# A change to a kernel

A Trainium2 kernel in raw Bass. Each change is traced through the code before it is run; then its result is given, and at the end why.

## The inputs

From the reference program:

~~~python
kernel_name = 'mk_adj_ffn_d1_adj_r2_4898e6'
~~~

The reference program's inputs, by name, type and shape:

~~~text
x: float32 [2048, 256]
adj: float32 [2048, 2048]
L0_gnn_W: float32 [512, 256]
L0_gnn_a_w: float32 [256]
L0_gnn_a_b: float32 []
L0_gnn_fc_w: float32 [256, 256]
L0_gnn_fc_b: float32 [256]
L0_ffn_Wg: float32 [256, 8]
L0_ffn_bg: float32 [8]
L0_ffn_W1: float32 [8, 256, 1024]
L0_ffn_b1: float32 [8, 1024]
L0_ffn_W2: float32 [8, 1024, 256]
L0_ffn_b2: float32 [8, 256]
~~~

## The kernel

This version passes the check below. Parts that the changes do not touch are left out, as marked.

~~~python
from contextlib import ExitStack
import concourse.bass as bass
from concourse import mybir
F32 = mybir.dt.float32
F32R = mybir.dt.float32r
I32 = mybir.dt.int32
ALU = mybir.AluOpType
ACT = mybir.ActivationFunctionType
AXIS = mybir.AxisListType.X
P = 128
SLOPE = 0.2
MASKED = -9000000000000000.0
LN_EPS = 1e-05
GATE_EPS = 0.01
BANK = 512
def graph_attention_experts(nc, x, adj, gnn_w, a_w, a_b, fc_w, fc_b, gate_w, gate_b, w1, b1, w2, b2, out):
    N, D = x.shape
    E, _, FF = w1.shape
    T = N // P
    DB = D // P
    FB = FF // P
    QUADS = N // BANK
    JQ = BANK // P
    TOPK = 2
    PAIRS = TOPK * N
    TILE = 2 * P
    SLOTS = (PAIRS - E) // P + E
    HALF = E - 1
    FULL = (SLOTS - HALF) // 2
    TILES = FULL + HALF
    TE = T * E
    NO_TOKEN = 2.0 * N
    HBANKS = FB // 2
    B2K = 32 + E
    FCK = 33
    EARLY_ROWS, LATE_ROWS = slice(0, T - 2), slice(T - 2, T)
    HOTS = 4
    WARM_START, WARM_CHOICE, WARM_RANK, WARM_GATHER = 38, 26, 22, 24
    CONSTS = 10
    assert D == 256 and N == 2048 and FB == 8 and TE == P and SLOTS == 2 * FULL + HALF
    ctx = ExitStack()
    with ctx:
        def sb(name, shape, dt=F32):
            return ctx.enter_context(nc.sbuf_tensor(name, shape, dt))
        def sem(name):
            return ctx.enter_context(nc.semaphore(name))
        ident = sb("ident", [P, P])
        ones = sb("ones", [P, P])
        below = sb("below", [P, P])
        same_expert = sb("same_expert", [P, E])
        earlier = sb("earlier", [P, T, E])
# ... lines 52 to 77 left out
        b2_parts = sb("b2_parts", [B2K, D], F32R)
        row_expert = sb("row_expert", [P, 1])
        b2_choice = sb("b2_choice", [B2K, TILES])
        b2_select = sb("b2_select", [B2K, P], F32R)
# ... lines 82 to 88 left out
        def at(name, offset, shape, dt=F32):
            return nc.alloc_sbuf_tensor_at(name, shape, dt, offset=base + offset)
        K = 1024
        w1_sb = at("w1_sb", 0, [P, E, DB, FF])
        LOW = E * DB * FF * 4
        w2_sb = at("w2_sb", LOW, [P, E, FB, D])
        A = LOW + E * FB * D * 4
        B, C, X, Z = A + 16 * K, A + 32 * K, A + 48 * K, A + 64 * K
# ... lines 97 to 108 left out
        def spare(name, shape, dt=F32):
            size = 4
            for n in shape[1:]:
                size *= n
            offset = early[0]
            early[0] = offset + (size + 31) // 32 * 32
            assert early[0] <= LOW
            return at(name, offset, shape, dt)
# ... lines 117 to 129 left out
        xn2_t = at("xn2_t", B, [P, DB, N])
        logits_t = at("logits_t", C, [E, N])
        rt = [X]
        def routing(name, shape, dt=F32):
            size = 4
            for n in shape[1:]:
                size *= n
            offset = rt[0]
            rt[0] = offset + (size + 31) // 32 * 32
            assert rt[0] <= Z
            return at(name, offset, shape, dt)
        logits = routing("logits", [P, T, E])
        gates = routing("gates", [P, T, E])
        gates2 = routing("gates2", [P, T, E])
        hots = routing("hots", [P, TOPK, T, E])
        cand = routing("cand", [P, T, E])
        chosen = routing("chosen", [P, T, E])
        picked = routing("picked", [P, TOPK, T, E])
        position = routing("position", [P, T, E])
        totals = routing("totals", [P, P])
        cmp = routing("cmp", [P, E, T])
        late = routing("late", [P, T, E])
        top = routing("top", [P, TOPK, T])
        top_id = routing("top_id", [P, TOPK, T])
        top_w = routing("top_w", [P, TOPK, T])
        norm = routing("norm", [P, T])
# ... lines 156 to 173 left out
        w2_hi = at("w2_hi", A, [P, FB, D], F32R)
        w2_lo = at("w2_lo", A + 8 * K, [P, FB, D], F32R)
        h_hi = at("h_hi", B, [P, FB, TILE], F32R)
        h_lo = at("h_lo", B + 8 * K, [P, FB, TILE], F32R)
        w1_hi = at("w1_hi", C, [P, DB, FF], F32R)
        w1_lo = at("w1_lo", C + 8 * K, [P, DB, FF], F32R)
        w1_full = at("w1_full", C, [P, DB, FF])
        xt_hi = at("xt_hi", X, [P, 2, DB, TILE], F32R)
        xt_lo = at("xt_lo", X + 4 * K, [P, 2, DB, TILE], F32R)
        xt_full = at("xt_full", X, [P, 2, DB, TILE])
        h_full = at("h_full", X + 8 * K, [P, 2, BANK])
        y_sb = at("y_sb", X + 12 * K, [P, 2, 2, D])
        x_rows = at("x_rows", Z, [P, 2, 2, D])
        bank = [ctx.enter_context(nc.psum_tensor(f"bank{i}", [P, BANK], F32)) for i in range(8)]
        turn_bank, attn_bank, wide_bank, value_bank = bank[0:4], bank[4:6], bank[6:8], bank[4:8]
        h_bank, y_bank, xt_bank = bank[0:4], bank[4:6], bank[6:8]
        xn2_dram = nc.dram_tensor("xn2_dram", [N, D], F32).ap()
# ... lines 191 to 197 left out
        xt_turned = sem("xt_turned"); xt_even = sem("xt_even"); xt_odd = sem("xt_odd")
# ... lines 199 to 208 left out
        logits_shifted = sem("logits_shifted"); weights_ready = sem("weights_ready")
# ... lines 210 to 212 left out
        b2_selected = sem("b2_selected"); routed_b1 = sem("routed_b1")
# ... lines 214 to 218 left out
        w2_hi_ready = sem("w2_hi_ready"); w2_lo_ready = sem("w2_lo_ready")
        h_psum = sem("h_psum"); h_full_ready = sem("h_full_ready")
# ... lines 221 to 227 left out
        w2_view = w2.rearrange("e (b p) d -> p e b d", p=P)
        XG = 4
        SMALL = 6
        LATE = 5
        def half_tile(t):
            return isinstance(t, int) and t >= FULL
        def done(t, full, half):
            return full * t if not isinstance(t, int) or t <= FULL else full * FULL + half * (t - FULL)
        def per_expert(ap, n=T):
            return ap.unsqueeze(2).to_broadcast([P, n, E])
        block = ctx.enter_context(nc.Block())
        @block.sync
        def _(sp):
# ... lines 241 to 243 left out
            sp.dma_start(gnn_ws[:, :, :], gnn_w.rearrange("(b p) f -> p b f", p=P)).then_inc(small_in, 16)
            sp.dma_start(aw_rows[:, :], a_w.unsqueeze(0).to_broadcast([P, D])).then_inc(small_in, 16)
            sp.dma_start(fc_ext[:, :, 0:D], fc_w.rearrange("(b p) f -> p b f", p=P)).then_inc(small_in, 16)
            sp.dma_start(ab_col[:, :], a_b.unsqueeze(0).to_broadcast([P, 1])).then_inc(small_in, 16)
            sp.wait_ge(bias_zero, 1)
            sp.dma_start(fcb_raw[0:1, :], fc_b.unsqueeze(0)).then_inc(small_in, 16)
            sp.dma_start(fcb_raw[32:33, :], fc_b.unsqueeze(0)).then_inc(small_in, 16)
            for t in range(2):
                sp.dma_start(adj_sb[:, t, :], adj_tiles[:, t, :]).then_inc(adj_in[t], 16)
# ... lines 253 to 256 left out
            sp.dma_start(gate_ws[:, :, :], gate_w.rearrange("(b p) e -> p b e", p=P)).then_inc(late_in, 16)
            sp.dma_start(gate_bs[:, :], gate_b.unsqueeze(0).to_broadcast([P, E])).then_inc(late_in, 16)
            def load_w1(t, e, half):
                sp.dma_start(w1_sb[:, e, half, :], w1_view[:, e, half, :]).then_inc(w1_in, 16)
# ... lines 261 to 288 left out
            def after(instruction):
                instruction.then_inc(pool_step, 1)
                steps[0] += 1
                pool.wait_ge(pool_step, steps[0])
# ... lines 293 to 316 left out
            def total(t):
                pool.wait_ge(probs_ready, 2 * t + 2)
                pool.tensor_tensor(row_sum[:, bass.ds(t, 1)], half_sums[:, bass.ds(t, 1), 0],
                                   half_sums[:, bass.ds(t, 1), 1], ALU.add).then_inc(sum_ready, 1)
            def leaky(t, par):
                pool.wait_ge(relu_ready, 3 * t + 1)
                pool.tensor_tensor(e_max[:, par:par + 1], z_max[:, par:par + 1],
                                   relu_max[:, par:par + 1], ALU.add).then_inc(e_max_ready, 1)
                pool.wait_ge(e_max_ready, t + 1)
                pool.tensor_tensor(neg_max[:, par:par + 1], e_max[:, par:par + 1], minus_one[:, :], ALU.mult)\
                    .then_inc(neg_max_ready, 1)
                for half in range(2):
                    cols = slice(half * N // 2, (half + 1) * N // 2)
                    pool.wait_ge(relu_ready, 3 * t + 2 + half)
                    pool.tensor_tensor(z[:, par, cols], z[:, par, cols], relu_part[:, cols], ALU.add)\
                        .then_inc(e_ready, 1)
# ... lines 333 to 354 left out
            def gather(t, par):
                n, col = (1, done(t, 2, 1)) if half_tile(t) else (2, 2 * t)
                pool.tensor_copy(gather_now[:, par, 0:n], gather_idx[:, bass.ds(col, n)]).then_inc(gather_cols, 1)
                pool.wait_ge(xn2_out, 16 * XG)
                pool.wait_ge(gather_cols, t + 1)
                pool.sem_inc(pool_passed, 1)
                for h in range(n):
                    pool.indirect_dma_start(
                        out=x_rows[:, par, h, :], out_offset=None, in_=xn2_dram,
                        in_offset=bass.IndirectOffsetOnAxis(ap=gather_now[:, par, h:h + 1], axis=0))\
                        .then_inc(rows_in[par], 16)
# ... lines 366 to 379 left out
            def step(t, par):
                if not isinstance(t, int) or t + 3 < TILES:
                    if not isinstance(t, int) or t + 3 >= 2:
                        pool.wait_ge(xt_psum, t + 2)
                    gather(t + 3, 1 - par)
                if not isinstance(t, int) or t >= 1:
                    add(t - 1, 1 - par)
# ... lines 387 to 397 left out
        def evict_turned(eng, stage, unit, copy, done, dst):
            g, b = unit // DB, unit % DB
            eng.wait_ge(xt_turned, stage * DB * QUADS + unit + 1)
            copy(dst[:, b, g * BANK:(g + 1) * BANK], turn_bank[unit % 4][:, :]).then_inc(done, 1)
        @block.scalar
        def _(act):
            def copy(dst, src):
                return act.activation(dst, src, ACT.Copy)
            def square_root(n, ts):
                act.wait_ge(ln_var, n)
                act.activation(spread[:, ts], newton[:, ts], ACT.Sqrt).then_inc(ln_std, 1)
            def preload(func, n):
                act.wait_ge(preloaded, n)
                act.activation(table_scratch[:, :], minus_one[:, :] if func == ACT.Exp else ones[:, 0:1], func)\
                    .then_inc(preloaded, 1)
            def normalise(t, dst, done):
                act.activation(dst[:, t, :], x_sb[:, t, :], ACT.Identity, scale=rstd[:, t:t + 1],
                               bias=centre[:, t:t + 1]).then_inc(done, 1)
            def relu_row(t, par):
                act.wait_ge(z_ready, t + 1)
                act.activation(relu_max[:, par:par + 1], z_max[:, par:par + 1], ACT.Relu,
                               scale=(1 - SLOPE) / SLOPE, bias=s1_pos[:, bass.ds(t, 1)]).then_inc(relu_ready, 1)
            def relu(t, par, half):
                cols = slice(half * N // 2, (half + 1) * N // 2)
                act.activation(relu_part[:, cols], z[:, par, cols], ACT.Relu, scale=(1 - SLOPE) / SLOPE,
                               bias=s1_pos[:, bass.ds(t, 1)]).then_inc(relu_ready, 1)
            def exponent(t, par, half):
                cols = slice(half * N // 2, (half + 1) * N // 2)
                act.wait_ge(e_ready, 2 * t + half + 1)
                if half == 0:
                    act.wait_ge(neg_max_ready, t + 1)
                if not isinstance(t, int) or t > 1:
                    act.wait_ge(turned, 4 * t + 2 * half - 6)
                act.activation(probs[:, par, cols], z[:, par, cols], ACT.Exp, bias=neg_max[:, par:par + 1],
                               accum_out=half_sums[:, bass.ds(t, 1), half]).then_inc(probs_ready, 1)
            def round_turned(t, q):
                act.wait_ge(turned, 4 * t + q + 1)
                copy(pt_hi[:, q, :], turn_bank[q][:, :]).then_inc(pt_hi_ready, 1)
# ... lines 436 to 468 left out
            def round_value(t):
                act.wait_ge(v_psum, t + 1)
                copy(v_hi[:, t, :], value_bank[t % 4][:, 0:D]).then_inc(v_hi_ready, 1)
# ... lines 472 to 504 left out
                attention(t, t % 2)
            square_root(2, EARLY_ROWS)
            attention(T - 1, 1)
            act.wait_ge(centre_ready, 2)
            for t in range(1, T - 2, 2):
                normalise(t, xn2, xn_odd)
            square_root(3, LATE_ROWS)
            evict_turned(act, 1, 0, copy, xt_even, xn2_t)
            evict_turned(act, 1, 1, copy, xt_odd, xn2_t)
            act.wait_ge(centre_ready, 3)
            normalise(T - 1, xn2, xn_odd)
            def gate_rows(g):
                act.wait_ge(gate_psum, g + 1)
                copy(logits_t[:, g * BANK:(g + 1) * BANK], wide_bank[g % 2][0:E, :]).then_inc(gate_ready, 1)
            for g in range(1, QUADS):
                evict_turned(act, 1, DB * g, copy, xt_even, xn2_t)
                gate_rows(g - 1)
            gate_rows(QUADS - 1)
            preload(ACT.Exp, 1)
            act.wait_ge(logits_shifted, 1)
            act.activation(gates2[:, :, :], logits[:, :, :], ACT.Exp).then_inc(exp_ready, 1)
            act.wait_ge(totals_psum, 1)
            copy(totals[:, :], wide_bank[0][:, 0:P]).then_inc(totals_ready, 1)
            act.wait_ge(b1_turned, 1)
            copy(b1_cols[:, :], wide_bank[1][:, 0:E * FB]).then_inc(b1_ready, 1)
            act.wait_ge(experts_known, 1)
            act.wait_ge(w1_in, 16 * DB * E)
            act.wait_ge(b1_ready, 1)
            def expert_of(t):
                return act.value_load(tile_expert[0:1, bass.ds(t, 1)], min_val=0, max_val=E - 1)
            def round_w1(t, c, e):
                cols = slice(c * FF // 2, (c + 1) * FF // 2)
                if half_tile(t - 1):
                    act.wait_ge(h_psum, done(t - 1, 4, 2) + c + 1)
                elif not isinstance(t, int) or t > 0:
                    act.wait_ge(h_psum, 4 * t + 2 * c - 2)
                dst = w1_full if half_tile(t) else w1_hi
                copy(dst[:, :, cols].unsqueeze(1), w1_sb[:, bass.ds(e, 1), :, cols]).then_inc(w1_hi_ready, 1)
            def round_w2(t, c, e):
                rows = slice(c * FB // 2, (c + 1) * FB // 2)
                if half_tile(t - 1):
                    act.wait_ge(h_used, done(t - 1, 4, 2) + c + 1)
                elif not isinstance(t, int) or t > 0:
                    act.wait_ge(h_used, 4 * t + 2 * c - 2)
                copy(w2_hi[:, rows, :].unsqueeze(1), w2_sb[:, bass.ds(e, 1), rows, :]).then_inc(w2_hi_ready, 1)
            def round_x(t, par):
                n = P if half_tile(t) else TILE
                act.wait_ge(xt_psum, t + 1)
                if not isinstance(t, int) or t > 1:
                    act.wait_ge(h_psum, done(t - 1, 4, 2))
                dst = xt_full if half_tile(t) else xt_hi
                copy(dst[:, par, :, 0:n], xt_bank[par][:, 0:DB * n].rearrange("p (b n) -> p b n", b=DB))\
                    .then_inc(x_hi_ready, 1)
            def bias_relu(t, b, e):
                k, n, m = (2 * (t % 2) + b, P, 4) if half_tile(t) else (b, TILE, 2)
                banks_before = done(t, 4, 2) + b
                act.wait_ge(h_psum, banks_before + 1)
                if not isinstance(t, int) or banks_before >= 2:
                    act.wait_ge(h_lo_ready, banks_before - 1)
                for i in range(m):
                    act.activation(h_full[:, b % 2, i * n:(i + 1) * n], h_bank[k][:, i * n:(i + 1) * n],
                                   ACT.Relu, bias=b1_cols[:, bass.ds(e * FB + m * b + i, 1)])\
                        .then_inc(h_full_ready, 1)
            def weigh(t, par):
                n, col = (1, done(t, 2, 1)) if half_tile(t) else (2, 2 * t)
                act.wait_ge(h_used, done(t + 1, 4, 2))
                if not isinstance(t, int) or t > 1:
                    act.wait_ge(added, done(t - 1, 32, 16))
                for h in range(n):
                    act.activation(y_sb[:, par, h, :], y_bank[par if half_tile(t) else h][:, 0:D], ACT.Copy,
                                   scale=slot_weight[:, bass.ds(col + h, 1)]).then_inc(y_ready, 1)
            e_first = expert_of(0)
            round_w1(0, 0, e_first)
            round_w1(0, 1, e_first)
            act.wait_ge(slots_psum, 1)
            copy(slots_t[:, :], attn_bank[0][0:2 * SLOTS, 0:P]).then_inc(slots_ready, 1)
            def step(t, par):
                static = isinstance(t, int)
                if not static or t >= 1:
                    weigh(t - 1, 1 - par)
                if not static or 0 <= t < TILES:
                    if static and t == 0:
                        act.wait_ge(w2_in, 16 * E)
                    e = expert_of(t)
                    round_w2(t, 0, e)
                    round_w2(t, 1, e)
                hidden = not static or 0 <= t + 1 < TILES
                ahead = not static or t + 2 < TILES
                e_next = expert_of(t + 1) if hidden else None
                split_w1 = ahead and not (static and t == -2)
                x_first = static and t == -1
                e_ahead = expert_of(t + 2) if split_w1 else None
                if x_first:
                    round_x(t + 2, par)
                if hidden:
                    bias_relu(t + 1, 0, e_next)
                if split_w1:
                    round_w1(t + 2, 0, e_ahead)
                if hidden:
                    bias_relu(t + 1, 1, e_next)
                if split_w1:
                    round_w1(t + 2, 1, e_ahead)
                if ahead and not x_first:
                    round_x(t + 2, par)
                if hidden and not half_tile(t + 1):
                    bias_relu(t + 1, 2, e_next)
                    bias_relu(t + 1, 3, e_next)
# ... lines 612 to 620 left out
        def _(vec):
            steps = [0]
            def after(instruction):
                instruction.then_inc(route, 1)
                steps[0] += 1
                vec.wait_ge(route, steps[0])
            def count(instruction):
                instruction.then_inc(route, 1)
                steps[0] += 1
            def row_moments(stage, ts):
                for t in range(T)[ts]:
                    vec.wait_ge(ln_step, stage * T + t + 1)
                    vec.bn_aggr(moments[:, t, :], stats[:, t, :]).then_inc(ln_done, 1)
                vec.wait_ge(ln_done, stage * T + ts.stop)
                vec.tensor_scalar(newton[:, ts], moments[:, ts, 1], LN_EPS, None, ALU.add).then_inc(ln_var, 1)
            def inverse_root(n, ts):
                vec.wait_ge(ln_std, n)
                after(vec.reciprocal(rstd[:, ts], spread[:, ts]))
                after(vec.tensor_tensor(spread[:, ts], rstd[:, ts], rstd[:, ts], ALU.mult))
                after(vec.tensor_tensor(spread[:, ts], spread[:, ts], newton[:, ts], ALU.mult))
                after(vec.tensor_scalar(spread[:, ts], spread[:, ts], -0.5, 1.5, ALU.mult, ALU.add))
                after(vec.tensor_tensor(rstd[:, ts], rstd[:, ts], spread[:, ts], ALU.mult))
                vec.scalar_tensor_tensor(centre[:, ts], moments[:, ts, 0], -1.0, rstd[:, ts], ALU.mult, ALU.mult)\
                    .then_inc(centre_ready, 1)
            def normalise(t, dst):
                vec.tensor_scalar(dst[:, t, :], x_sb[:, t, :], moments[:, t, 0:1], rstd[:, t:t + 1],
                                  ALU.subtract, ALU.mult).then_inc(xn_even, 1)
            def statistics(t):
                vec.bn_stats(stats[:, bass.ds(t, 1), :], x_sb[:, bass.ds(t, 1), :]).then_inc(ln_step, 1)
# ... lines 650 to 674 left out
            def mask(t, par, turn):
                vec.wait_ge(adj_in[par], 16 * turn + 16)
                vec.tensor_scalar(adj_sb[:, par, :], adj_sb[:, par, :], 0.0, MASKED, ALU.is_le, ALU.mult)\
                    .then_inc(mask_ready, 1)
            def masked(t):
                vec.wait_ge(mask_ready, t + 1)
                if not isinstance(t, int) or t > 1:
                    vec.wait_ge(probs_ready, 2 * t - 2)
            def spread_s2(t, par):
                vec.tensor_tensor_reduce(z[:, par, :], adj_sb[:, par, :], s2_rows[:, :], 1.0, -3.0e38,
                                         ALU.add, ALU.max, z_max[:, par:par + 1]).then_inc(z_ready, 1)
            def rest_turned(t, q):
                vec.wait_ge(pt_hi_ready, 4 * t + q + 1)
                vec.tensor_tensor(pt_lo[:, q, :], turn_bank[q][:, :], pt_hi[:, q, :].bitcast(F32), ALU.subtract)\
                    .then_inc(pt_lo_ready, 1)
            def finish_rows(t, par):
                vec.wait_ge(sum_ready, t + 1)
                vec.reciprocal(row_rcp[:, bass.ds(t, 1)], row_sum[:, bass.ds(t, 1)]).then_inc(rcp_ready, 1)
                vec.wait_ge(attn_psum, t + 1)
                vec.wait_ge(rcp_ready, t + 1)
                vec.scalar_tensor_tensor(x_sb[:, bass.ds(t, 1), :], attn_bank[par][:, 0:D].unsqueeze(1),
                                         row_rcp[:, bass.ds(t, 1)], x_sb[:, bass.ds(t, 1), :],
                                         ALU.mult, ALU.add).then_inc(x1_ready, 1)
# ... lines 698 to 720 left out
            def rest_value(t):
                vec.wait_ge(v_hi_ready, t + 1)
                vec.tensor_scalar(s1_pos[:, t:t + 1], value_bank[t % 4][:, D:D + 1], ab_col[:, :], 1 - SLOPE,
                                  ALU.add, ALU.mult).then_inc(s1_ready, 1)
                vec.tensor_tensor(v_lo[:, t, :], value_bank[t % 4][:, 0:D], v_hi[:, t, :].bitcast(F32),
                                  ALU.subtract).then_inc(v_ready, 1)
# ... lines 727 to 768 left out
            for t in range(0, T - 2, 2):
                normalise(t, xn2)
            vec.wait_ge(x1_ready, T - 1)
            statistics(T - 2)
            finish_rows(T - 1, 1)
            vec.wait_ge(x1_ready, T)
            statistics(T - 1)
            row_moments(1, LATE_ROWS)
# ... lines 777 to 779 left out
            for unit in range(3, DB * QUADS, 2):
                evict_turned(vec, 1, unit, vec.tensor_copy, xt_odd, xn2_t)
            def grid(ap, axis):
                return ap.unsqueeze(axis).to_broadcast([P, T, E])
            vec.wait_ge(out_init, 16 * XG)
            vec.wait_ge(logits_psum, 1)
            after(vec.tensor_tensor(logits[:, :, :], attn_bank[0][:, 0:TE].rearrange("p (t e) -> p t e", e=E),
                                    grid(gate_bs[:, :], 1), ALU.add))
            after(vec.tensor_reduce(norm[:, :], logits[:, :, :], AXIS, ALU.max))
            vec.tensor_tensor(logits[:, :, :], logits[:, :, :], grid(norm[:, :], 2), ALU.subtract)\
                .then_inc(logits_shifted, 1)
            vec.wait_ge(exp_ready, 1)
            after(vec.tensor_reduce(norm[:, :], gates2[:, :, :], AXIS, ALU.add))
            after(vec.reciprocal(norm[:, :], norm[:, :]))
            after(vec.tensor_tensor(gates[:, :, :], gates2[:, :, :], grid(norm[:, :], 2), ALU.mult))
            def choose(k, src, hot):
                after(vec.tensor_reduce(top[:, k, :], src, AXIS, ALU.max))
                after(vec.tensor_tensor(cand[:, :, :], src, grid(top[:, k, :], 2), ALU.is_equal))
                after(vec.tensor_tensor(cand[:, :, :], cand[:, :, :], grid(id_less[:, :], 1), ALU.mult))
                after(vec.tensor_reduce(top_id[:, k, :], cand[:, :, :], AXIS, ALU.min))
                after(vec.tensor_tensor(hot, grid(id_less[:, :], 1), grid(top_id[:, k, :], 2), ALU.is_equal))
            choose(0, gates[:, :, :], hots[:, 0, :, :])
            after(vec.scalar_tensor_tensor(gates2[:, :, :], hots[:, 0, :, :], -2.0, gates[:, :, :], ALU.mult, ALU.add))
            choose(1, gates2[:, :, :], hots[:, 1, :, :])
            vec.tensor_tensor(chosen[:, :, :], hots[:, 0, :, :], hots[:, 1, :, :], ALU.add).then_inc(chosen_ready, 1)
            after(vec.tensor_tensor(norm[:, :], top[:, 0, :], top[:, 1, :], ALU.add))
            after(vec.tensor_scalar(norm[:, :], norm[:, :], GATE_EPS, None, ALU.add))
            after(vec.reciprocal(norm[:, :], norm[:, :]))
            after(vec.tensor_tensor(top_w[:, :, :], top[:, :, :],
                                    norm[:, :].unsqueeze(1).to_broadcast([P, TOPK, T]), ALU.mult))
            vec.wait_ge(position_psum, 1)
            after(vec.tensor_tensor(cmp[:, :, :], attn_bank[1][:, TE:TE + E].unsqueeze(2).to_broadcast([P, E, T]),
                                    block_limits[:, :].unsqueeze(1).to_broadcast([P, E, T]), ALU.is_gt))
            count(vec.tensor_reduce(blocks_of[:, :], cmp[:, :, :], AXIS, ALU.add))
            after(vec.tensor_reduce(pairs_of[:, :], cmp[:, :, 1::2], AXIS, ALU.add))
# ... lines 815 to 845 left out
            def pairs(ap, n):
                return ap.rearrange("p k t -> p (k t)").unsqueeze(2).to_broadcast([P, kt, n])
# ... lines 848 to 862 left out
            def expert_of(t):
                return vec.value_load(tile_expert[0:1, bass.ds(t, 1)], min_val=0, max_val=E - 1)
            def rest_w1(t, c, e):
                cols = slice(c * FF // 2, (c + 1) * FF // 2)
                vec.wait_ge(w1_hi_ready, 2 * t + c + 1)
                vec.tensor_tensor(w1_lo[:, :, cols].unsqueeze(1), w1_sb[:, bass.ds(e, 1), :, cols],
                                  w1_hi[:, :, cols].bitcast(F32).unsqueeze(1), ALU.subtract).then_inc(w1_lo_ready, 1)
            e_first = expert_of(0)
            rest_w1(0, 0, e_first)
            vec.wait_ge(slots_turned, 1)
            slot_token = attn_bank[1][:, 0:SLOTS]
            vec.tensor_scalar(gather_idx[:, :], slot_token, -1.0, 0.0, ALU.add, ALU.max).then_inc(tables, 1)
            after(vec.tensor_scalar(slot_empty[:, :], slot_token, 0.0, NO_TOKEN, ALU.is_equal, ALU.mult))
            vec.scalar_tensor_tensor(add_idx[:, :], slot_token, -1.0, slot_empty[:, :], ALU.add, ALU.add)\
                .then_inc(tables, 1)
            vec.tensor_copy(slot_weight[:, :], attn_bank[1][:, SLOTS:2 * SLOTS]).then_inc(tables, 1)
            rest_w1(0, 1, e_first)
            def rest_w2(t, c, e):
                rows = slice(c * FB // 2, (c + 1) * FB // 2)
                vec.wait_ge(w2_hi_ready, 2 * t + c + 1)
                vec.tensor_tensor(w2_lo[:, rows, :].unsqueeze(1), w2_sb[:, bass.ds(e, 1), rows, :],
                                  w2_hi[:, rows, :].bitcast(F32).unsqueeze(1), ALU.subtract).then_inc(w2_lo_ready, 1)
            def rest_x(t, par):
                vec.wait_ge(x_hi_ready, t + 1)
                vec.tensor_tensor(xt_lo[:, par, :, :], xt_bank[par][:, :].rearrange("p (b n) -> p b n", b=DB),
                                  xt_hi[:, par, :, :].bitcast(F32), ALU.subtract).then_inc(x_lo_ready, 1)
            def split_hidden(t, b):
                half = half_tile(t)
# ... lines 891 to 893 left out
                full = h_full[:, b % 2, :].rearrange("p (i n) -> p i n", n=n)
                vec.wait_ge(h_full_ready, 8 * t + (4 * b + 4 if half else 2 * b + 2))
                if not isinstance(t, int) or t > 0:
                    vec.wait_ge(h_used, done(t - 1, 4, 2) + (2 * b + 2 if half and t == FULL else b + 1))
                vec.tensor_copy(hi, full).then_inc(h_hi_ready, 1)
                vec.wait_ge(h_hi_ready, done(t, 4, 2) + b + 1)
                vec.tensor_tensor(h_lo[:, blocks, 0:n], full, hi.bitcast(F32), ALU.subtract)\
                    .then_inc(h_lo_ready, 1)
            def select_bias(t):
                if not isinstance(t, int) or t > 0:
                    vec.wait_ge(h_used, done(t, 4, 2))
                vec.tensor_scalar(b2_select[:, :], ones[0:B2K, :], b2_choice[:, bass.ds(t, 1)], None, ALU.mult)\
                    .then_inc(b2_selected, 1)
            def step(t, par):
                static = isinstance(t, int)
                if not static or 0 <= t < TILES:
                    select_bias(t)
                    e = expert_of(t)
                    rest_w2(t, 0, e)
                    rest_w2(t, 1, e)
                hidden = not static or 0 <= t + 1 < TILES
                ahead = not static or t + 2 < TILES
                ahead = ahead and not half_tile(t + 2)
                split_w1 = ahead and not (static and t == -2)
                x_first = static and t == -1
                e_ahead = expert_of(t + 2) if split_w1 else None
                if x_first:
                    rest_x(t + 2, par)
                if split_w1:
                    rest_w1(t + 2, 0, e_ahead)
                if hidden:
                    split_hidden(t + 1, 0)
                if split_w1:
                    rest_w1(t + 2, 1, e_ahead)
                if ahead and not x_first:
                    rest_x(t + 2, par)
                if hidden:
                    split_hidden(t + 1, 1)
                if hidden and not half_tile(t + 1):
                    split_hidden(t + 1, 2)
                    split_hidden(t + 1, 3)
# ... lines 935 to 942 left out
        def _(pe):
            def turn_rows(stage, src, unit):
                g, b = unit // DB, unit % DB
                if b == 0:
                    pe.wait_ge(xn_even, stage * T // 2 + 2 * g + 2)
                    pe.wait_ge(xn_odd, stage * T // 2 + 2 * g + 2)
                if unit >= 4:
                    pe.wait_ge(xt_odd if b else xt_even, stage * QUADS + unit // 2 - 1)
                for j in range(JQ):
                    mm = pe.transpose(turn_bank[unit % 4][:, j * P:(j + 1) * P],
                                      src[:, JQ * g + j, b * P:(b + 1) * P], ident[:, :])
                mm.then_inc(xt_turned, 1)
            def keep_busy(n):
                for _ in range(n):
                    pe.matmul(turn_bank[0][:, 0:P], ident[:, :], ones[:, :], start=True, stop=True)
            pe.wait_ge(consts, CONSTS)
            keep_busy(WARM_START)
            for unit in range(DB * QUADS):
                turn_rows(0, xn, unit)
            pe.wait_ge(c_ready, DB)
            for c in range(QUADS):
                pe.wait_ge(xt_even, c + 1)
                pe.wait_ge(xt_odd, c + 1)
                if c >= 2:
                    pe.wait_ge(s2_ready, c - 1)
                for b in range(DB):
                    mm = pe.matmul(wide_bank[c % 2][:, :], c2_wide[:, b, :], xn_t[:, b, c * BANK:(c + 1) * BANK],
                                   start=(b == 0), stop=(b == DB - 1))
                mm.then_inc(s2_psum, 1)
            def value(t):
                if 2 <= t < 4:
                    pe.wait_ge(s2_ready, t + 1)
                if t >= 4:
                    pe.wait_ge(v_ready, t - 3)
                for b in range(DB):
                    pe.matmul(value_bank[t % 4][:, 0:D + 1], xn_t[:, b, t * P:(t + 1) * P], fc_ext[:, b, :],
                              start=(b == 0), stop=False)
                pe.matmul(value_bank[t % 4][:, 0:D], ones_r[:, :], fcb_parts[:, :], start=False, stop=True)\
                    .then_inc(v_psum, 1)
            def turn(t, par, q):
                if q % 2 == 0:
                    pe.wait_ge(probs_ready, 2 * t + q // 2 + 1)
                if not isinstance(t, int) or t > 0:
                    pe.wait_ge(pt_lo_ready, 4 * t + q - 3)
                for j in range(JQ):
                    c = (JQ * q + j) * P
                    mm = pe.transpose(turn_bank[q][:, j * P:(j + 1) * P], probs[:, par, c:c + P], ident[:, :])
                mm.then_inc(turned, 1)
# ... lines 991 to 1003 left out
            def attention(t, par):
                for q in range(QUADS):
                    attend(t, par, q)
                    if not isinstance(t, int) or t + 1 < T:
                        turn(t + 1, 1 - par, q)
# ... lines 1009 to 1024 left out
            def gate(g):
                pe.wait_ge(xt_even, QUADS + g + 1)
                pe.wait_ge(xt_odd, QUADS + g + 1)
                if g >= 2:
                    pe.wait_ge(gate_ready, g - 1)
                for b in range(DB):
                    mm = pe.matmul(wide_bank[g % 2][0:E, :], gate_ws[:, b, :], xn2_t[:, b, g * BANK:(g + 1) * BANK],
                                   start=(b == 0), stop=(b == DB - 1))
                mm.then_inc(gate_psum, 1)
            pe.wait_ge(late_in, 16 * LATE)
            for g in range(QUADS):
                for b in range(DB):
                    turn_rows(1, xn2, DB * g + b)
                if g > 0:
                    gate(g - 1)
            gate(QUADS - 1)
            pe.wait_ge(x1_ready, T - 1)
            for t in range(T):
                if t % JQ == 0:
                    pe.wait_ge(gate_ready, t // JQ + 1)
                mm = pe.transpose(attn_bank[0][:, t * E:(t + 1) * E], logits_t[:, t * P:(t + 1) * P],
                                  ident[0:E, 0:E])
            mm.then_inc(logits_psum, 1)
            pe.transpose(wide_bank[1][:, 0:E * FB], b1_raw[:, :], ident[0:E * FB, 0:E * FB]).then_inc(b1_turned, 1)
            keep_busy(WARM_CHOICE)
            pe.wait_ge(chosen_ready, 1)
            hot = chosen[:, :, :].rearrange("p t e -> p (t e)")
            pe.matmul(wide_bank[0][:, 0:P], hot, ones[:, :], start=True, stop=True).then_inc(totals_psum, 1)
            pe.matmul(attn_bank[1][:, 0:TE], below[:, :], hot, start=True, stop=False)
            pe.wait_ge(totals_ready, 1)
# ... lines 1055 to 1059 left out
            for i in range(TOPK * T):
# ... lines 1061 to 1064 left out
                mm = pe.matmul(attn_bank[0][0:2 * SLOTS, 0:P], slot_vals[:, i, :, :].rearrange("p v s -> p (v s)"),
                               in_row[:, i, :], start=(i == 0), stop=(i == TOPK * T - 1))
            mm.then_inc(slots_psum, 1)
            pe.wait_ge(slots_ready, 1)
            pe.transpose(attn_bank[1][:, 0:2 * SLOTS], slots_t[:, :], ident[0:2 * SLOTS, 0:2 * SLOTS])\
# ... lines 1070 to 1089 left out
            def first_layer(t, par):
                pe.wait_ge(x_lo_ready, t + 1)
                for b in range(HBANKS):
# ... lines 1093 to 1096 left out
                    for i in range(2):
# ... lines 1098 to 1100 left out
                        for n, (left, right, d) in enumerate(passes):
                            mm = pe.matmul(h_bank[b][:, i * TILE:(i + 1) * TILE], left[:, d, cols],
                                           right[:, par, d, :], start=(n == 0), stop=(n == len(passes) - 1))
                    mm.then_inc(h_psum, 1)
            def first_layer_half(t, par):
                pe.wait_ge(x_hi_ready, t + 1)
                for b in range(2):
# ... lines 1108 to 1113 left out
                    for i in range(4):
                        cols = slice((4 * b + i) * P, (4 * b + i + 1) * P)
                        for d in range(DB):
                            mm = pe.matmul(h_bank[k][:, i * P:(i + 1) * P], w1_full[:, d, cols],
                                           xt_full[:, par, d, 0:P], start=(d == 0), stop=(d == DB - 1))
                    mm.then_inc(h_psum, 1)
            def second_layer(t, par):
                half = half_tile(t)
                if half:
                    pe.wait_ge(y_ready, done(max(t - 1, FULL), 2, 1))
                elif not isinstance(t, int) or t > 0:
                    pe.wait_ge(y_ready, 2 * t)
                banks = [(0, y_bank[par])] if half else [(0, y_bank[0]), (1, y_bank[1])]
                pe.wait_ge(b2_selected, t + 1)
                for h, y in banks:
                    pe.matmul(y[:, 0:D], b2_select[:, :], b2_parts[:, :], start=True, stop=False)
                for b in range(2 if half else HBANKS):
                    pe.wait_ge(h_lo_ready, done(t, 4, 2) + b + 1)
                    if half or b % 2 == 0:
                        pe.wait_ge(w2_lo_ready, 2 * t + (b if half else b // 2) + 1)
                    for fb in range(4 * b, 4 * b + 4) if half else range(2 * b, 2 * b + 2):
                        for h, y in banks:
                            rows = slice(h * P, (h + 1) * P)
                            for left, right in ((h_hi, w2_hi), (h_hi, w2_lo), (h_lo, w2_hi)):
                                mm = pe.matmul(y[:, 0:D], left[:, fb, rows], right[:, fb, :], start=False,
                                               stop=(fb == FB - 1 and left is h_lo))
                    mm.then_inc(h_used, 1)
            def step(t, par, half):
                static = isinstance(t, int)
                if not static or t + 2 < TILES:
                    turn_x(t + 2, par, half + 1)
                if not static or 0 <= t + 1 < TILES:
                    if half_tile(t + 1):
                        first_layer_half(t + 1, 1 - par)
                    else:
                        first_layer(t + 1, 1 - par)
                if not static or t >= 0:
                    second_layer(t, par)
# ... lines 1152 to 1160 left out
_INS = ["x", "adj", "L0_gnn_W", "L0_gnn_a_w", "L0_gnn_a_b", "L0_gnn_fc_w", "L0_gnn_fc_b", "L0_ffn_Wg",
        "L0_ffn_bg", "L0_ffn_W1", "L0_ffn_b1", "L0_ffn_W2", "L0_ffn_b2"]
def kernel(**inputs):
# ... lines 1164 to 1168 left out
    for name in _INS:
        a = np.ascontiguousarray(inputs[name]).reshape(np.shape(inputs[name]) or (1,))
        arrays[name] = a
        args.append(nc.dram_tensor(name, a.shape, mybir.dt.from_np(a.dtype), kind="ExternalInput").ap())
    shape = arrays["x"].shape
    args.append(nc.dram_tensor("out", shape, F32, kind="ExternalOutput").ap())
# ... lines 1175 to 1177 left out
~~~

## The check

Each version is built for the chip and then run in the instruction-level simulator with its race detector on. The run must end, and the outputs must be finite and agree with the reference within bounds. A version can fail by a data race, a semaphore race, a deadlock, NaN or inf, wrong values, a read of memory that it has not written, or a refusal by the build. The simulator fills memory that was never written with NaN and refuses most reads of bytes that still belong to an earlier tile.

## Change 1, to the kernel above

~~~diff
--- before.py
+++ after.py
@@ -12,6 +12,7 @@
 MASKED = -9000000000000000.0
 LN_EPS = 1e-05
 GATE_EPS = 0.01
+FAR_BELOW = -1.0e30
 BANK = 512
 def graph_attention_experts(nc, x, adj, gnn_w, a_w, a_b, fc_w, fc_b, gate_w, gate_b, w1, b1, w2, b2, out):
     N, D = x.shape
@@ -35,7 +36,7 @@
     FCK = 33
     EARLY_ROWS, LATE_ROWS = slice(0, T - 2), slice(T - 2, T)
     HOTS = 4
-    WARM_START, WARM_CHOICE, WARM_RANK, WARM_GATHER = 38, 26, 22, 24
+    WARM_START, WARM_NORM, WARM_CHOICE, WARM_RANK, WARM_GATHER = 42, 6, 17, 28, 24
     CONSTS = 10
     assert D == 256 and N == 2048 and FB == 8 and TE == P and SLOTS == 2 * FULL + HALF
     ctx = ExitStack()
@@ -140,7 +141,10 @@
             return at(name, offset, shape, dt)
         logits = routing("logits", [P, T, E])
         gates = routing("gates", [P, T, E])
-        gates2 = routing("gates2", [P, T, E])
+        shifted = routing("shifted", [P, T, E])
+        others = routing("others", [P, T, E])
+        top_less = routing("top_less", [P, TOPK, T])
+        top_exp = routing("top_exp", [P, TOPK, T])
         hots = routing("hots", [P, TOPK, T, E])
         cand = routing("cand", [P, T, E])
         chosen = routing("chosen", [P, T, E])
@@ -177,6 +181,8 @@
         h_lo = at("h_lo", B + 8 * K, [P, FB, TILE], F32R)
         w1_hi = at("w1_hi", C, [P, DB, FF], F32R)
         w1_lo = at("w1_lo", C + 8 * K, [P, DB, FF], F32R)
+        last_hi = at("last_hi", C, [P, FB, D], F32R)
+        last_lo = at("last_lo", C + 8 * K, [P, FB, D], F32R)
         w1_full = at("w1_full", C, [P, DB, FF])
         xt_hi = at("xt_hi", X, [P, 2, DB, TILE], F32R)
         xt_lo = at("xt_lo", X + 4 * K, [P, 2, DB, TILE], F32R)
@@ -231,6 +237,8 @@
         LATE = 5
         def half_tile(t):
             return isinstance(t, int) and t >= FULL
+        def second_parts(t):
+            return (last_hi, last_lo) if isinstance(t, int) and t == TILES - 1 else (w2_hi, w2_lo)
         def done(t, full, half):
             return full * t if not isinstance(t, int) or t <= FULL else full * FULL + half * (t - FULL)
         def per_expert(ap, n=T):
@@ -508,8 +516,8 @@
             act.wait_ge(centre_ready, 2)
             for t in range(1, T - 2, 2):
                 normalise(t, xn2, xn_odd)
+            evict_turned(act, 1, 0, copy, xt_even, xn2_t)
             square_root(3, LATE_ROWS)
-            evict_turned(act, 1, 0, copy, xt_even, xn2_t)
             evict_turned(act, 1, 1, copy, xt_odd, xn2_t)
             act.wait_ge(centre_ready, 3)
             normalise(T - 1, xn2, xn_odd)
@@ -522,7 +530,9 @@
             gate_rows(QUADS - 1)
             preload(ACT.Exp, 1)
             act.wait_ge(logits_shifted, 1)
-            act.activation(gates2[:, :, :], logits[:, :, :], ACT.Exp).then_inc(exp_ready, 1)
+            act.activation(gates[:, :, :], shifted[:, :, :], ACT.Exp).then_inc(exp_ready, 1)
+            act.wait_ge(logits_shifted, 2)
+            act.activation(top_exp[:, :, :], top_less[:, :, :], ACT.Exp).then_inc(exp_ready, 1)
             act.wait_ge(totals_psum, 1)
             copy(totals[:, :], wide_bank[0][:, 0:P]).then_inc(totals_ready, 1)
             act.wait_ge(b1_turned, 1)
@@ -542,11 +552,13 @@
                 copy(dst[:, :, cols].unsqueeze(1), w1_sb[:, bass.ds(e, 1), :, cols]).then_inc(w1_hi_ready, 1)
             def round_w2(t, c, e):
                 rows = slice(c * FB // 2, (c + 1) * FB // 2)
-                if half_tile(t - 1):
+                if isinstance(t, int) and t == TILES - 1:
+                    act.wait_ge(h_psum, done(TILES, 4, 2))
+                elif half_tile(t - 1):
                     act.wait_ge(h_used, done(t - 1, 4, 2) + c + 1)
                 elif not isinstance(t, int) or t > 0:
                     act.wait_ge(h_used, 4 * t + 2 * c - 2)
-                copy(w2_hi[:, rows, :].unsqueeze(1), w2_sb[:, bass.ds(e, 1), rows, :]).then_inc(w2_hi_ready, 1)
+                copy(second_parts(t)[0][:, rows, :].unsqueeze(1), w2_sb[:, bass.ds(e, 1), rows, :]).then_inc(w2_hi_ready, 1)
             def round_x(t, par):
                 n = P if half_tile(t) else TILE
                 act.wait_ge(xt_psum, t + 1)
@@ -580,7 +592,8 @@
             copy(slots_t[:, :], attn_bank[0][0:2 * SLOTS, 0:P]).then_inc(slots_ready, 1)
             def step(t, par):
                 static = isinstance(t, int)
-                if not static or t >= 1:
+                last = static and t == TILES - 1
+                if (not static or t >= 1) and not last:
                     weigh(t - 1, 1 - par)
                 if not static or 0 <= t < TILES:
                     if static and t == 0:
@@ -588,6 +601,8 @@
                     e = expert_of(t)
                     round_w2(t, 0, e)
                     round_w2(t, 1, e)
+                if last:
+                    weigh(t - 1, 1 - par)
                 hidden = not static or 0 <= t + 1 < TILES
                 ahead = not static or t + 2 < TILES
                 e_next = expert_of(t + 1) if hidden else None
@@ -785,27 +800,29 @@
             vec.wait_ge(logits_psum, 1)
             after(vec.tensor_tensor(logits[:, :, :], attn_bank[0][:, 0:TE].rearrange("p (t e) -> p t e", e=E),
                                     grid(gate_bs[:, :], 1), ALU.add))
-            after(vec.tensor_reduce(norm[:, :], logits[:, :, :], AXIS, ALU.max))
-            vec.tensor_tensor(logits[:, :, :], logits[:, :, :], grid(norm[:, :], 2), ALU.subtract)\
-                .then_inc(logits_shifted, 1)
-            vec.wait_ge(exp_ready, 1)
-            after(vec.tensor_reduce(norm[:, :], gates2[:, :, :], AXIS, ALU.add))
-            after(vec.reciprocal(norm[:, :], norm[:, :]))
-            after(vec.tensor_tensor(gates[:, :, :], gates2[:, :, :], grid(norm[:, :], 2), ALU.mult))
             def choose(k, src, hot):
                 after(vec.tensor_reduce(top[:, k, :], src, AXIS, ALU.max))
+                if k == 0:
+                    vec.tensor_tensor(shifted[:, :, :], logits[:, :, :], grid(top[:, 0, :], 2), ALU.subtract)\
+                        .then_inc(logits_shifted, 1)
                 after(vec.tensor_tensor(cand[:, :, :], src, grid(top[:, k, :], 2), ALU.is_equal))
                 after(vec.tensor_tensor(cand[:, :, :], cand[:, :, :], grid(id_less[:, :], 1), ALU.mult))
                 after(vec.tensor_reduce(top_id[:, k, :], cand[:, :, :], AXIS, ALU.min))
                 after(vec.tensor_tensor(hot, grid(id_less[:, :], 1), grid(top_id[:, k, :], 2), ALU.is_equal))
-            choose(0, gates[:, :, :], hots[:, 0, :, :])
-            after(vec.scalar_tensor_tensor(gates2[:, :, :], hots[:, 0, :, :], -2.0, gates[:, :, :], ALU.mult, ALU.add))
-            choose(1, gates2[:, :, :], hots[:, 1, :, :])
+            choose(0, logits[:, :, :], hots[:, 0, :, :])
+            after(vec.scalar_tensor_tensor(others[:, :, :], hots[:, 0, :, :], FAR_BELOW, logits[:, :, :],
+                                           ALU.mult, ALU.add))
+            choose(1, others[:, :, :], hots[:, 1, :, :])
             vec.tensor_tensor(chosen[:, :, :], hots[:, 0, :, :], hots[:, 1, :, :], ALU.add).then_inc(chosen_ready, 1)
-            after(vec.tensor_tensor(norm[:, :], top[:, 0, :], top[:, 1, :], ALU.add))
-            after(vec.tensor_scalar(norm[:, :], norm[:, :], GATE_EPS, None, ALU.add))
+            vec.tensor_tensor(top_less[:, :, :], top[:, :, :], top[:, 0:1, :].to_broadcast([P, TOPK, T]), ALU.subtract)\
+                .then_inc(logits_shifted, 1)
+            vec.wait_ge(exp_ready, 1)
+            after(vec.tensor_reduce(norm[:, :], gates[:, :, :], AXIS, ALU.add))
+            vec.wait_ge(exp_ready, 2)
+            after(vec.scalar_tensor_tensor(norm[:, :], norm[:, :], GATE_EPS, top_exp[:, 0, :], ALU.mult, ALU.add))
+            after(vec.tensor_tensor(norm[:, :], norm[:, :], top_exp[:, 1, :], ALU.add))
             after(vec.reciprocal(norm[:, :], norm[:, :]))
-            after(vec.tensor_tensor(top_w[:, :, :], top[:, :, :],
+            after(vec.tensor_tensor(top_w[:, :, :], top_exp[:, :, :],
                                     norm[:, :].unsqueeze(1).to_broadcast([P, TOPK, T]), ALU.mult))
             vec.wait_ge(position_psum, 1)
             after(vec.tensor_tensor(cmp[:, :, :], attn_bank[1][:, TE:TE + E].unsqueeze(2).to_broadcast([P, E, T]),
@@ -880,8 +897,9 @@
             def rest_w2(t, c, e):
                 rows = slice(c * FB // 2, (c + 1) * FB // 2)
                 vec.wait_ge(w2_hi_ready, 2 * t + c + 1)
-                vec.tensor_tensor(w2_lo[:, rows, :].unsqueeze(1), w2_sb[:, bass.ds(e, 1), rows, :],
-                                  w2_hi[:, rows, :].bitcast(F32).unsqueeze(1), ALU.subtract).then_inc(w2_lo_ready, 1)
+                hi, lo = second_parts(t)
+                vec.tensor_tensor(lo[:, rows, :].unsqueeze(1), w2_sb[:, bass.ds(e, 1), rows, :],
+                                  hi[:, rows, :].bitcast(F32).unsqueeze(1), ALU.subtract).then_inc(w2_lo_ready, 1)
             def rest_x(t, par):
                 vec.wait_ge(x_hi_ready, t + 1)
                 vec.tensor_tensor(xt_lo[:, par, :, :], xt_bank[par][:, :].rearrange("p (b n) -> p b n", b=DB),
@@ -907,10 +925,10 @@
             def step(t, par):
                 static = isinstance(t, int)
                 if not static or 0 <= t < TILES:
-                    select_bias(t)
                     e = expert_of(t)
                     rest_w2(t, 0, e)
                     rest_w2(t, 1, e)
+                    select_bias(t)
                 hidden = not static or 0 <= t + 1 < TILES
                 ahead = not static or t + 2 < TILES
                 ahead = ahead and not half_tile(t + 2)
@@ -952,9 +970,9 @@
                     mm = pe.transpose(turn_bank[unit % 4][:, j * P:(j + 1) * P],
                                       src[:, JQ * g + j, b * P:(b + 1) * P], ident[:, :])
                 mm.then_inc(xt_turned, 1)
-            def keep_busy(n):
+            def keep_busy(n, spare_bank=turn_bank[0]):
                 for _ in range(n):
-                    pe.matmul(turn_bank[0][:, 0:P], ident[:, :], ones[:, :], start=True, stop=True)
+                    pe.matmul(spare_bank[:, 0:P], ident[:, :], ones[:, :], start=True, stop=True)
             pe.wait_ge(consts, CONSTS)
             keep_busy(WARM_START)
             for unit in range(DB * QUADS):
@@ -1032,13 +1050,15 @@
                                    start=(b == 0), stop=(b == DB - 1))
                 mm.then_inc(gate_psum, 1)
             pe.wait_ge(late_in, 16 * LATE)
+            pe.wait_ge(x1_ready, T - 1)
             for g in range(QUADS):
                 for b in range(DB):
                     turn_rows(1, xn2, DB * g + b)
+                if g == 1:
+                    keep_busy(WARM_NORM, attn_bank[0])
                 if g > 0:
                     gate(g - 1)
             gate(QUADS - 1)
-            pe.wait_ge(x1_ready, T - 1)
             for t in range(T):
                 if t % JQ == 0:
                     pe.wait_ge(gate_ready, t // JQ + 1)
@@ -1119,14 +1139,12 @@
                     mm.then_inc(h_psum, 1)
             def second_layer(t, par):
                 half = half_tile(t)
+                hi, lo = second_parts(t)
                 if half:
                     pe.wait_ge(y_ready, done(max(t - 1, FULL), 2, 1))
                 elif not isinstance(t, int) or t > 0:
                     pe.wait_ge(y_ready, 2 * t)
                 banks = [(0, y_bank[par])] if half else [(0, y_bank[0]), (1, y_bank[1])]
-                pe.wait_ge(b2_selected, t + 1)
-                for h, y in banks:
-                    pe.matmul(y[:, 0:D], b2_select[:, :], b2_parts[:, :], start=True, stop=False)
                 for b in range(2 if half else HBANKS):
                     pe.wait_ge(h_lo_ready, done(t, 4, 2) + b + 1)
                     if half or b % 2 == 0:
@@ -1134,9 +1152,13 @@
                     for fb in range(4 * b, 4 * b + 4) if half else range(2 * b, 2 * b + 2):
                         for h, y in banks:
                             rows = slice(h * P, (h + 1) * P)
-                            for left, right in ((h_hi, w2_hi), (h_hi, w2_lo), (h_lo, w2_hi)):
-                                mm = pe.matmul(y[:, 0:D], left[:, fb, rows], right[:, fb, :], start=False,
-                                               stop=(fb == FB - 1 and left is h_lo))
+                            for left, right in ((h_hi, hi), (h_hi, lo), (h_lo, hi)):
+                                mm = pe.matmul(y[:, 0:D], left[:, fb, rows], right[:, fb, :],
+                                               start=(fb == 0 and right is hi and left is h_hi), stop=False)
+                    if b == (2 if half else HBANKS) - 1:
+                        pe.wait_ge(b2_selected, t + 1)
+                        for h, y in banks:
+                            mm = pe.matmul(y[:, 0:D], b2_select[:, :], b2_parts[:, :], start=False, stop=True)
                     mm.then_inc(h_used, 1)
             def step(t, par, half):
                 static = isinstance(t, int)
~~~

### Trace

1. The hunks in order.
 - `FAR_BELOW`; warm counts, with `WARM_NORM` new.
 - `gates2` out; `shifted`, `others`, `top_less`, `top_exp` in, in region X.
 - `last_hi`, `last_lo` at C and C+8K, and `second_parts(t)`.
 - ACT: `evict_turned(act, 1, 0, ...)` before `square_root(3, ...)`; two Exp calls.
 - `round_w2` at the last tile waits on `h_psum`; `weigh` moves behind it.
 - Vector: top-2 taken on logits, new normalisation; `rest_w2` uses `second_parts`; `select_bias` moves after `rest_w2`.
 - PE: `keep_busy` takes a bank; `x1_ready` wait moves earlier; six warm matmuls into `attn_bank[0]`; bias matmul goes last and `start` moves.

2. Constants: N=2048 gives T=16, and TE=128 gives E=8. SLOTS = 4088//128+8 = 39, HALF=7, FULL=16, TILES=23. The last tile is t=22, static and half.

3. Space in X. The change removes 512 B and adds 512+512+128+128 = 1280 B, so growth is 768 B. Printed routing tensors total 7872 B of 16384; the rest are left out, so the full total cannot be formed. Growth is small.

4. Mathematics of the gates. Previously the weight was p_k/(p0+p1+eps), with p=exp/S. Now `norm` = S, then S*0.01+e0, then +e1, then reciprocal, times `top_exp`. This is e_k/(e0+e1+eps*S), the same value. For `others`, a cold entry is 0*(-1e30)+logit = logit, and the hot one is about -1e30, finite and never the maximum. Exp is monotone, so the choice agrees except for logits that round to equal gates.

5. Semaphores of the gates. `shifted` is written after `after(... top[:, 0] ...)` and increments `logits_shifted` to 1. `top_less` follows both reductions, each passed through `after`, and makes it 2. ACT waits 1, writes `gates`, then waits 2 and writes `top_exp`. Vector waits `exp_ready` 1 before summing `gates` and 2 before `top_exp`. Each count has one in-order producer, so 2 means both. The Trainium skill's VectorE page warns that a same-engine read-after-write needs a semaphore; `logits`, `top`, `others`, hots and every `norm` stage go through `after`. `shifted` and `top_less` are read by ACT only.

6. Can the second ACT wait close a cycle? ACT waits `logits_shifted` 2 before copying `totals`. Vector reaches that increment right after `chosen_ready`, without waiting on ACT between the two. It waits `position_psum` only afterwards. PE needs `chosen_ready`, then `totals_ready`, which ACT gives after both Exps. No cycle. `gates2` has no printed user left.

7. ACT swap. `evict_turned(act,1,0)` waits `xt_turned` 9. PE unit 0 of stage 1 needs `xn_even` 10 and `xn_odd` 10, so rows 0 to 3. ACT has already issued its odd rows 1..13, and vector does the even rows before `inverse_root(3)` could need `ln_std` 3. PE also now needs `x1_ready` 15, which comes from `finish_rows(14)`; vector's `wait_ge(x1_ready, T - 1)` is before its late moments, and nothing printed before that depends on stage-1 transposes. No cycle.
 Does the earlier write into `xn2_t` at B hit attention data? The lines giving B's earlier tenant are left out. The eviction still waits for a PE transpose issued after attention, and the Trainium skill's PSUM page says MATMULs complete in program order, so PE's reads are over. Vector's split work feeding that attention is over too.

8. Warm matmuls into bank 4. `keep_busy(WARM_NORM, attn_bank[0])` runs at g=1. Its last reader is `finish_rows(14, 0)`, whose increment makes `x1_ready` 15; `pe.wait_ge(x1_ready, T - 1)` now stands before the loop. `finish_rows(15, 1)` may still run, but it reads bank 5. No other engine touches bank 4 until `logits_psum`. The scratch values are overwritten by the logit transposes, whose 16*8=128 columns cover 0:128. Operands `ident` and `ones` are constants. Closed.
 The other counts act on `turn_bank[0]` and only alter how many repeats occur.

9. `last_hi` over `w1_full`. `[P, FB, D]` is 8*256*4 = 8192 B, exactly `w1_full` and half of the pair. ACT waits `h_psum` done(23,4,2) = 64+14 = 78, which is PE's last first-layer increment; every PE read of C and C+8K has finished. PE issues that first layer in its step 21, before `second_layer(21)`, and ACT's `bias_relu(22, 1)` in step 21 already waits the same count: banks_before+1 = 77+1 = 78. So the wait cannot block newly. Vector writes `last_lo` after `w2_hi_ready` 45 or 46, which ACT increments after that wait, so ordering is transitive. Vector's old `w1_hi` reads precede the PE work by `w1_lo_ready`.

10. Reader of the new parts. `second_layer(22)` waits `w2_lo_ready` 45 for b=0 and 46 for b=1. b=0 reads fb 0..3, rows 0..3 of c=0. b=1 reads 4..7. `w2_hi_ready` still rises by two per tile, so `2 * t + c + 1` holds.

11. `weigh(21)` after `round_w2(22)`. It waits `h_used` done(22)=76. Does PE's t=22 need it? Its `y_ready` wait is done(21,2,1) = 37, reached by `weigh(20)` in ACT step 21. `y_bank` alternates by par. No cycle; the final `weigh(22)` still follows in the next step, because `last` is false there.

12. `select_bias` later. For t=1 `rest_w2(1,0)` used to follow an `h_used` 4 wait on vector. Now its protection is `w2_hi_ready` 3, incremented by ACT after `h_used` 2 (4*1-2), so `w2_lo` rows 0..3 are free; c=1 has `h_used` 4. At t=16 c=0 waits 62, c=1 waits 64. At t=17 c=0 waits done(16)+1=65 and c=1 waits 66. All match the rows PE has finished. `b2_select` itself is rewritten only after `h_used` done(t), whose increment is now attached to the bias matmul that reads it, the last in the tile.

13. PE side of the bias. `pe.wait_ge(b2_selected, t + 1)` sits before the last increment of tile t. Vector reaches `select_bias(t)` after `rest_w2(t)`, before any `split_hidden(t+1, ...)` that waits on tile t's `h_used`. For t=0 there is no `h_used` wait at all. ACT's `round_w2(t, 1)` needs all of tile t-1, whose bias was selected in the previous step. No cycle.

14. PSUM flags. For each `y`, the first matmul is fb=0, `(h_hi, hi)`, and `hi` is bound once per call, so `right is hi` holds: start=True there only. The `lo` pass fails `right is hi`, and the third fails `left is h_hi`. With two banks each gets its own start, in banks 4 and 5. All later ones cover the same 128 partitions and 256 columns, so they accumulate as the Trainium skill's PSUM page states. The bias has stop=True for each bank, and `mm` is the last one. Operands stay float32r on both sides.

15. First y write at t=0. The `b2_selected` wait no longer guards `attn_bank[1]`, read by vector for slot tables. PE now waits `h_lo_ready` 1 and `w2_lo_ready` 1, and vector issues `rest_w2(0,0)` after the `slot_weight` copy; the VectorE queue is strict FIFO and the next op waits for the pipe to empty after a held one. `tables` increments also exist, and hidden lines leading to the gather use that data: `y_bank` work needs `h_lo_ready`, downstream of x rows gathered by `gather_idx`. The increment of `h_lo_ready` comes after `h_hi_ready` waits on vector, well past the copy. Closed.

16. Weighing: no fault was found. The riskiest new access is `last_hi`/`last_lo` over the first-layer weights, closed by `act.wait_ge(h_psum, done(TILES, 4, 2))`; next is bank 4, closed by the moved `x1_ready` wait. What remains open is the left-out placement of routing tensors and B's earlier tenants. The forecast is a pass.

Verdict before the run: it passes the check (chance of passing: 87 in 100).

### Result

The version passed the check.

## Why change 1 passed

A near version failed with a data race:

~~~text
PsumBankConflict: PSUM bank conflict (core 0): Activation READ(bank0) and the earlier PE WRITE(bank0) both use PSUM bank 0, partitions 0-31, and nothing orders them: the earlier instruction is PE instruction #1174 and engine Activation is only synchronized with PE instructions through #1158.
Prior Instruction I-5059 :  PE Matmult out=[dt.float32@bank0_set:[[512, 128], [1, 128]]] in=[dt.float32@ones_set:[[128, 128], [1, 128]], dt.float32@ident_set:[[128, 128], [1, 128]]] start_tensor_calc=True stop_tensor_calc=True tile_size=(128, 128) tile_position=(0, 0) 
[cut]
~~~

From that version to this one:

~~~diff
--- before.py
+++ after.py
@@ -971,7 +971,7 @@
                                       src[:, JQ * g + j, b * P:(b + 1) * P], ident[:, :])
                 mm.then_inc(xt_turned, 1)
-            def keep_busy(n):
+            def keep_busy(n, spare_bank=turn_bank[0]):
                 for _ in range(n):
-                    pe.matmul(turn_bank[0][:, 0:P], ident[:, :], ones[:, :], start=True, stop=True)
+                    pe.matmul(spare_bank[:, 0:P], ident[:, :], ones[:, :], start=True, stop=True)
             pe.wait_ge(consts, CONSTS)
             keep_busy(WARM_START)
@@ -1051,13 +1051,13 @@
                 mm.then_inc(gate_psum, 1)
             pe.wait_ge(late_in, 16 * LATE)
+            pe.wait_ge(x1_ready, T - 1)
             for g in range(QUADS):
                 for b in range(DB):
                     turn_rows(1, xn2, DB * g + b)
                 if g == 1:
-                    keep_busy(WARM_NORM)
+                    keep_busy(WARM_NORM, attn_bank[0])
                 if g > 0:
                     gate(g - 1)
             gate(QUADS - 1)
-            pe.wait_ge(x1_ready, T - 1)
             for t in range(T):
                 if t % JQ == 0:
~~~

The weak place is the new warm burst between `turn_rows` for units 2 and 3 and `gate(0)`. PE may write a scratch bank there only if its last reader is finished.

The near version wrote `turn_bank[0]`, which is bank 0. Stage-1 unit 0 had just been transposed into that bank, and ACT copies it out in `evict_turned(act, 1, 0, ...)` after `xt_turned` reaches 9. That wait orders ACT behind unit 0 only. PE first waits for this copy in `gate(0)`, with `xt_even` at QUADS + 0 + 1 = 5, which comes after the burst. The message names this conflict: Activation READ(bank0) against a PE Matmult of `ones` and `ident` into bank 0, with Activation synchronised only through #1158, before #1174. The read is likely unit 0's copy, since its own instruction is cut. The burst could also overwrite the transposed rows before they are copied.

The passing version writes `attn_bank[0]`, bank 4. Its last reader is `finish_rows(14, 0)`, whose increment brings `x1_ready` to 15, and `pe.wait_ge(x1_ready, T - 1)` now stands before the loop. `finish_rows(15, 1)` reads bank 5. The next reader of bank 4 waits for `logits_psum`.

The rule comes from the message and the Trainium skill's PSUM page: two engines must be ordered per bank and quadrant.

The trace in hindsight. The forecast was right, and step 8 decided it: `x1_ready` 15 frees bank 4 before the burst. It did not say why bank 0 would have been unsafe there.

Step 13 is false at the last tile: "ACT's `round_w2(t, 1)` needs all of tile t-1". At t=22 it waits for `h_psum` 78 and for no `h_used`. The conclusion of no cycle stands.

Step 15 is false in "the next op waits for the pipe to empty after a held one". The Trainium skill's VectorE page has the held instruction itself wait for every earlier one. That step also leaned on left-out gather and first-layer lines.

Steps 3 and 7 left the full routing total and region B's earlier tenants open. The printed `assert rt[0] <= Z` settles the first when the kernel is built; the pass settles the second in the simulator only; a chip run is not run.

To carry over. When dummy matmuls are added to keep PE busy, find the last reader of the PSUM bank they write and check that PE has waited for that read before the first of them, not only before the bank's next real use.
